# Two-branch MLP, complex attention over four states, interference and top layers

A Trainium2 kernel in raw Bass, and a series of changes to it. Each change is traced through the code, then its result is given.

The kernel runs as a sequence of phases, each with its own semaphores, and most of its matrix products split their operands into a high and a low float32r part and sum three products in PSUM. Phases hand intermediate tensors to one another through DRAM scratch such as `h_scr`, `s_scr` and `a_scr`. In `phase_attention` the 1024 tokens go by in 16 blocks of 64: blocks 0 and 1 are peeled and the rest run in a `Fori` loop, with block b's projections and scores interleaved with block b - 1's mixing and output projection. The tensor engine fills the eight PSUM banks, the scalar and vector engines empty them, and the sync queue moves the block inputs and outputs. Within the phase no engine follows another except through counted semaphores, whose thresholds are mostly written as a multiple of b plus an offset.

## The inputs

The reference program's inputs, by name, type and shape:

~~~text
r_x: float32 [1024, 2048]
ids: int32 [1024, 4]
tbl_0: float32 [1000000, 4]
tbl_1: float32 [10000, 4]
tbl_2: float32 [10000, 4]
tbl_3: float32 [100000, 4]
W_top1: float32 [2560, 512]
b_top1: float32 [512]
W_top2: float32 [512, 256]
b_top2: float32 [256]
W_top3: float32 [256, 1]
L0_rec_er_W1: float32 [2048, 2048]
L0_rec_er_b1: float32 [2048]
L0_rec_er_g1: float32 [2048]
L0_rec_er_be1: float32 [2048]
L0_rec_er_W2: float32 [2048, 2048]
L0_rec_er_b2: float32 [2048]
L0_rec_ei_W1: float32 [2048, 2048]
L0_rec_ei_b1: float32 [2048]
L0_rec_ei_g1: float32 [2048]
L0_rec_ei_be1: float32 [2048]
L0_rec_ei_W2: float32 [2048, 2048]
L0_rec_ei_b2: float32 [2048]
L0_rec_Wq_r: float32 [512, 512]
L0_rec_bq_r: float32 [512]
L0_rec_Wq_i: float32 [512, 512]
L0_rec_bq_i: float32 [512]
L0_rec_Wk_r: float32 [512, 512]
L0_rec_bk_r: float32 [512]
L0_rec_Wk_i: float32 [512, 512]
L0_rec_bk_i: float32 [512]
L0_rec_Wv_r: float32 [512, 512]
L0_rec_bv_r: float32 [512]
L0_rec_Wv_i: float32 [512, 512]
L0_rec_bv_i: float32 [512]
L0_rec_Wo_r: float32 [512, 512]
L0_rec_bo_r: float32 [512]
L0_rec_Wo_i: float32 [512, 512]
L0_rec_bo_i: float32 [512]
L0_rec_int_Wr: float32 [4, 512, 512]
L0_rec_int_Wi: float32 [4, 512, 512]
L0_rec_meas_Mr: float32 [512, 512]
L0_rec_meas_Mi: float32 [512, 512]
L0_rec_post_W: float32 [512, 512]
L0_rec_post_b: float32 [512]
L0_rec_post_g: float32 [512]
L0_rec_post_be: float32 [512]
~~~

## The kernel

This version passes the check below. Parts that the changes do not touch are left out, as marked.

~~~python
from contextlib import ExitStack
import concourse.bass as bass
import concourse.mybir as mybir
F32 = mybir.dt.float32
F32R = mybir.dt.float32r
BF16 = mybir.dt.bfloat16
U32 = mybir.dt.uint32
ACT = mybir.ActivationFunctionType
ALU = mybir.AluOpType
AX = mybir.AxisListType
P = 128
TOK = 1024
IN, HID, D, N, OUT = 2048, 2048, 512, 4, 512
H = 8
HD = D // H
TOP1, TOP2 = 512, 256
LN_EPS = 1e-5
TINY = 1e-8
W = 512
TT = TOK // P
BT = 64
GB = P // N
KI = IN // P
KD = D // P
CHUNKS_A = 2 * HID // W + 1
MT = N * D // P
RAW = 4
SPL = 4
COL_B2 = 4 * KI
COL_BC = 4 * KI + 2 * MT
COL_PG = COL_BC + 8 * KD
COL_PBE = COL_PG + KD
COL_BVH = COL_PBE + KD
NCOL = COL_BVH + H
PC_ATT, PC_INT, PC_TOP = 0, 8 * KD, 8 * KD + 2 * N * KD
N_TOP = 2 * KD + KD + KD + KD // 2
NPIECE = PC_TOP + N_TOP
def split3(mm, out, ahi, alo, bhi, blo, first, last):
    mm(out, ahi, bhi, start=first, stop=False)
    mm(out, ahi, blo, start=False, stop=False)
    return mm(out, alo, bhi, start=False, stop=last)
class Stage:
    def __init__(self, nc, tag):
        self.nc, self.tag, self.ctx, self.sems = nc, tag, ExitStack(), []
    def sb(self, name, shape, dt=F32):
        return self.ctx.enter_context(self.nc.sbuf_tensor(f"{self.tag}_{name}", shape, dt))
    def sem(self, name):
        made = self.ctx.enter_context(self.nc.semaphore(f"{self.tag}_{name}"))
        self.sems.append(made)
        return made
def phase_constants(nc, g):
    s = Stage(nc, "c")
    with s.ctx:
        zeroed = s.sem("zeroed")
        made = s.sem("made")
        cols_in = s.sem("cols_in")
        g.spent = [zeroed, made, cols_in]
        block = s.ctx.enter_context(nc.Block())
        @block.sync
        def _(sp):
            sp.dma_start(g.cols[:, :], g.cols_in).then_inc(cols_in, 16)
            sp.wait_ge(cols_in, 16)
        @block.gpsimd
        def _(pool):
            pool.memset(g.ident[:, :], 0.0).then_inc(zeroed, 1)
            pool.memset(g.mask[:, :, :], 0.0).then_inc(zeroed, 1)
            pool.memset(g.eps_ln[:, :], LN_EPS).then_inc(zeroed, 1)
            pool.memset(g.tiny[:, :], TINY).then_inc(zeroed, 1)
            pool.memset(g.tiny_hd[:, :], TINY / HD).then_inc(zeroed, 1)
            pool.memset(g.none[:, :], 0.0).then_inc(zeroed, 1)
            pool.wait_ge(zeroed, 6)
            pool.affine_select(out=g.ident[:, :], in_=g.ident[:, :], compare_op=ALU.not_equal, fill=1.0, base=0,
                               pattern=[[-1, P]], channel_multiplier=1).then_inc(made, 1)
            for q in range(N):
                pool.wait_ge(made, q + 1)
                pool.affine_select(out=g.mask[:, :, :], in_=g.mask[:, :, :], compare_op=ALU.not_equal, fill=1.0,
                                   base=-GB * q, pattern=[[0, N], [-1, GB]], channel_multiplier=1).then_inc(made, 1)
            pool.wait_ge(made, N + 1)
def phase_first_layers(nc, g):
    s = Stage(nc, "a")
    XRAW = 4
    with s.ctx:
        xraw = s.sb("xraw", [P, XRAW, TOK])
        xhi = s.sb("xhi", [P, KI, TOK], F32R)
        xlo = s.sb("xlo", [P, KI, TOK], F32R)
        wraw = s.sb("wraw", [P, RAW, W])
        whi = s.sb("whi", [P, SPL, W], F32R)
        wlo = s.sb("wlo", [P, SPL, W], F32R)
        bias = s.sb("bias", [P, CHUNKS_A * W])
        hst = s.sb("hst", [P, TT, W])
        bias_in = s.sem("bias_in")
        w_loaded = [s.sem(f"w_loaded{i}") for i in range(RAW)]
        x_loaded = [s.sem(f"x_loaded{i}") for i in range(XRAW)]
        stored = [s.sem(f"stored{i}") for i in range(TT)]
        x_hi = s.sem("x_hi")
        x_split = s.sem("x_split")
        w_hi = s.sem("w_hi")
        w_split = s.sem("w_split")
        w_used = s.sem("w_used")
        bank_full = s.sem("bank_full")
        bank_read = s.sem("bank_read")
        stats_done = s.sem("stats_done")
        g.spent += [x_hi, x_split, w_hi, w_split, w_used, bank_full, bank_read, stats_done]
        block = s.ctx.enter_context(nc.Block())
        @block.sync
        def _(sp):
            sp.dma_start(bias[:, :], g.row1.rearrange("c n -> (c n)").partition_broadcast(P)).then_inc(bias_in, 16)
            with sp.Fori(0, CHUNKS_A) as c:
                for k in range(KI):
                    sp.wait_ge(w_split, c * KI + (k + 1))
                    sp.dma_start(wraw[:, k % RAW, :], g.w_first[c, k]).then_inc(w_loaded[k % RAW], 16)
        @block.gpsimd
        def _(pool):
            for k in range(KI):
                if k >= XRAW:
                    pool.wait_ge(x_split, k - XRAW + 1)
                pool.dma_start(xraw[:, k % XRAW, :], g.x_t[k]).then_inc(x_loaded[k % XRAW], 16)
            with pool.Fori(0, CHUNKS_A) as c:
                for t in range(TT):
                    pool.wait_ge(bank_read, c * TT + (TT + t + 1))
                    pool.dma_start(g.h_scr[c, t], hst[:, t, :]).then_inc(stored[t], 16)
            for t in range(TT):
                pool.wait_ge(stored[t], 16 * CHUNKS_A)
            pool.wait_ge(stats_done, TT * CHUNKS_A)
        @block.scalar
        def _(act):
            def w_high(c, k):
                act.wait_ge(w_loaded[k % RAW], c * (16 * KI // RAW) + 16 * (k // RAW + 1))
                act.wait_ge(w_used, c * KI + (k + 1))
                act.activation(whi[:, k % SPL, :], wraw[:, k % RAW, :], ACT.Copy).then_inc(w_hi, 1)
            for k in range(KI):
                act.wait_ge(x_loaded[k % XRAW], 16 * (k // XRAW + 1))
                act.activation(xhi[:, k, :], xraw[:, k % XRAW, :], ACT.Copy).then_inc(x_hi, 1)
                w_high(0, k)
            with act.Fori(1, CHUNKS_A) as c:
                for k in range(KI):
                    w_high(c, k)
        @block.vector
        def _(dve):
            def w_low(c, k):
                dve.wait_ge(w_hi, c * KI + (k + 1))
                dve.tensor_tensor(wlo[:, k % SPL, :], wraw[:, k % RAW, :], whi[:, k % SPL, :].bitcast(F32),
                                  ALU.subtract).then_inc(w_split, 1)
            def evacuate(c):
                for t in range(TT):
                    dve.wait_ge(bank_full, c * TT + (t + 1))
                    dve.wait_ge(stored[t], c * 16)
                    dve.wait_ge(stats_done, c * TT)
                    dve.tensor_tensor(hst[:, t, :], g.ps[:, t, :], bias[:, bass.ts(c, W)],
                                      ALU.add).then_inc(bank_read, 1)
                for t in range(TT):
                    dve.wait_ge(bank_read, c * TT + (TT + t + 1))
                    dve.bn_stats(g.stats[:, bass.ds(c * TT + t, 1), :], hst[:, t, :]).then_inc(stats_done, 1)
            dve.sem_inc(w_split, RAW)
            for k in range(KI):
                dve.wait_ge(x_hi, k + 1)
                dve.tensor_tensor(xlo[:, k, :], xraw[:, k % XRAW, :], xhi[:, k, :].bitcast(F32),
                                  ALU.subtract).then_inc(x_split, 1)
                w_low(0, k)
            dve.wait_ge(bias_in, 16)
            AHEAD = 3
            for k in range(AHEAD):
                w_low(1, k)
            evacuate(0)
            with dve.Fori(1, CHUNKS_A - 1) as c:
                for k in range(AHEAD, KI):
                    w_low(c, k)
                for k in range(AHEAD):
                    w_low(c + 1, k)
                evacuate(c)
            for k in range(AHEAD, KI):
                w_low(CHUNKS_A - 1, k)
            evacuate(CHUNKS_A - 1)
        @block.tensor
        def _(pe):
            pe.sem_inc(w_used, SPL)
            pe.sem_inc(bank_read, TT)
            with pe.Fori(0, CHUNKS_A) as c:
                for k in range(KI):
                    pe.wait_ge(x_split, k + 1)
                    pe.wait_ge(w_split, c * KI + (RAW + k + 1))
                    for t in range(TT):
                        if k == 0:
                            pe.wait_ge(bank_read, c * TT + (t + 1))
                        m = split3(pe.matmul, g.ps[:, t, :], xhi[:, k, t * P:(t + 1) * P], xlo[:, k, t * P:(t + 1) * P],
                                   whi[:, k % SPL, :], wlo[:, k % SPL, :], k == 0, k == KI - 1)
                        if k == KI - 1 and t < TT - 1:
                            m.then_inc(bank_full, 1)
                    if k < KI - 1:
                        m.then_inc(w_used, 1)
                m.then_inc(bank_full, 1)
                pe.drain().then_inc(w_used, 1)
def phase_second_layers(nc, g):
    s = Stage(nc, "b")
    CH, ST = 8, 8
    HW = 256
    AHEAD = 3
    with s.ctx:
# ... lines 199 to 232 left out
        def _(sp):
            with sp.Fori(0, 2 * CH) as c:
                for j in range(ST):
                    sp.wait_ge(w_split, c * ST + (j + 1))
                    sp.dma_start(wraw[:, j % RAW, :], g.w_second[c, j]).then_inc(w_loaded[j % RAW], 16)
        @block.gpsimd
        def _(pool):
            def load_h(br, j):
                pool.wait_ge(turned, br * KI + (2 * j + 2))
                src = g.h_scr[br * 4 + j // 2, :, :, (j % 2) * HW:(j % 2) * HW + HW]
                pool.dma_start(hl[:, j % 2, :, :], src.rearrange("t p f -> p t f")).then_inc(h_loaded[j % 2], 16)
            for old in g.spent:
                pool.sem_clear(old)
            load_h(0, 0)
            load_h(0, 1)
            for br in range(2):
                for j in range(2, ST):
                    load_h(br, j)
                if br == 0:
                    load_h(1, 0)
                    load_h(1, 1)
                with pool.Fori(0, KD) as k:
                    for pair in range(2):
                        for half in range(2):
                            for h, t, done, sent in ((0, shi, s_hi, st_hi), (1, slo, s_split, st_lo)):
                                pool.wait_ge(done, br * (4 * CH) + k * 8 + (4 * pair + 2 * half + 2 + 4 * h))
                                dst = g.s_scr.rearrange(
                                        "e h c p k n b -> p e h c k (n b)")[
                                    :, br:br + 1, h, half * (W // GB):(half + 1) * (W // GB), bass.ds(k, 1),
                                    2 * pair * GB:2 * pair * GB + 2 * GB]
                                pool.dma_start(dst.rearrange("p e c k x -> p (e c k) x"),
                                               t[:, half, :, :, :].bitcast(F32).rearrange("p c n b -> p c (n b)")).then_inc(
                                                   sent[half], 16)
            for half in range(2):
                pool.wait_ge(st_hi[half], 16 * 2 * CH)
                pool.wait_ge(st_lo[half], 16 * 2 * CH)
        @block.scalar
        def _(act):
            def w_high(c, j):
                act.wait_ge(w_loaded[j % RAW], c * (16 * ST // RAW) + 16 * (j // RAW + 1))
                act.wait_ge(w_used, c * ST + (j + 1))
                act.activation(whi[:, j % SPL, :, :].rearrange("p a n -> p (a n)"), wraw[:, j % RAW, :],
                               ACT.Copy).then_inc(w_hi, 1)
            def s_high(br, c):
                for b in range(4):
# ... lines 278 to 288 left out
            for br in range(2):
                for j in range(ST):
                    w_high(br * CH, j)
                    for k in (2 * j, 2 * j + 1):
                        act.wait_ge(turned, br * KI + (4 + k + 1))
                        act.wait_ge(g_split, br * KI + (k + 1))
                        if k == 0:
                            act.wait_ge(w_used, br * (CH * ST) + SPL)
                        act.activation(gf[:, k % 2, :], g.ps[:, 2 * (k % 2):2 * (k % 2) + 2, :].rearrange("p a n -> p (a n)"),
                                       ACT.Gelu, bias=gain_shift(br, 1, k),
# ... lines 299 to 314 left out
        def _(dve):
            def w_low(c, j):
                dve.wait_ge(w_hi, c * ST + (j + 1))
                dve.tensor_tensor(wlo[:, j % SPL, :, :].rearrange("p a n -> p (a n)"), wraw[:, j % RAW, :],
                                  whi[:, j % SPL, :, :].bitcast(F32).rearrange("p a n -> p (a n)"),
                                  ALU.subtract).then_inc(w_split, 1)
            def chunk_bias(cc):
                dve.tensor_copy(b2[:, :], g.cols[:, bass.ds(cc * 2 + COL_B2, 2)]).then_inc(b2_ready, 1)
# ... lines 323 to 377 left out
        def _(pe):
            def turn(br, k):
                pe.wait_ge(h_normed, br * ST + (k // 2 + 1))
                pe.wait_ge(gelu_done, br * KI + (k + 1))
                for t in range(TT):
                    m = pe.transpose(g.ps[:, 2 * (k % 2) + t // 4, (t % 4) * P:(t % 4 + 1) * P],
                                     hl[:, (k // 2) % 2, t, (k % 2) * P:(k % 2 + 1) * P], g.ident[:, :])
                m.then_inc(turned, 1)
            def multiply(cc, j, br=None):
                pe.wait_ge(w_split, cc * ST + (RAW + j + 1))
                if br is not None:
                    pe.wait_ge(g_split, br * KI + (2 + 2 * j + 2))
# ... lines 390 to 401 left out
                if j == ST - 1:
                    pe.drain().then_inc(w_used, 1)
                else:
                    mm.then_inc(w_used, 1)
            pe.sem_inc(w_used, SPL)
            pe.sem_inc(turned, 4)
# ... lines 408 to 425 left out
def phase_attention(nc, g):
    s = Stage(nc, "t")
    NB = TOK // BT
    C = N * BT
    NG = BT // GB
    GH = NG * 2
    NP = 8 * KD
    TR = 6
    M_Q, M_K, M_V, M_O = 0, 2, 4, 6
    with s.ctx:
# ... lines 436 to 457 left out
        w_loaded = [s.sem(f"w_loaded{i}") for i in range(TR)]
        w_hi = s.sem("w_hi")
        w_split = s.sem("w_split")
        s_loaded = [s.sem(f"s_loaded{e}") for e in range(2)]
        projected = s.sem("projected")
        q_read = s.sem("q_read")
        k_read = s.sem("k_read")
        v_full = s.sem("v_full")
        v_read = s.sem("v_read")
        scored = s.sem("scored")
        squared = s.sem("squared")
        summed = s.sem("summed")
        masked = s.sem("masked")
# ... lines 471 to 487 left out
        block = s.ctx.enter_context(nc.Block())
        b_q = g.ps[:, 0, :]
        b_k = g.ps[:, 1:3, :]
        b_sc = g.ps[:, 3:5, :]
        b_pm = g.ps[:, 5, :]
        b_vo = g.ps[:, 6:8, :]
        def raw(i):
            i %= TR
            if i < 2:
                return wraw[:, i, :]
            return at[:, (i - 2) // 2, (i - 2) % 2].rearrange("p e c -> p (e c)").bitcast(F32)
        def half(h):
            return slice(h * HD, (h + 1) * HD)
        def bcol(mat, m, rows=slice(0, P)):
            return g.cols[rows, COL_BC + mat * KD + m:COL_BC + mat * KD + m + 1]
# ... lines 503 to 506 left out
        def blocks(eng, body):
            body(0, True)
            body(1, False)
            with eng.Fori(2, NB) as b:
                body(b, False)
        @block.sync
        def _(sp):
            def load_s(b, e):
                for h in range(2):
                    src = g.s_scr[e, h].rearrange("c p k n b -> p c (k n b)")[:, bass.ds(b * NG, NG), :]
                    sp.dma_start(sx[:, e, h, :, :, :].bitcast(F32).rearrange("p g k c -> p g (k c)"),
                                 src).then_inc(s_loaded[e], 16)
            def store(b):
                for m in range(KD):
                    sp.wait_ge(a_split, b * 8 + (2 * m + 2))
                    for e in range(2):
                        for h, t in enumerate((ahi, alo)):
                            dst = g.a_scr.rearrange("b n p v k t -> b v k p n t")[bass.ds(b, 1), 2 * e + h, m]
                            sp.dma_start(dst.rearrange("o p n t -> p (o n) t"), t[:, m % 2, e, :].bitcast(F32).rearrange(
                                "p (n t) -> p n t", n=N)).then_inc(stored[m % 2], 16)
            def reload(b):
                sp.wait_ge(projected, b * 8 + 8)
                for e in range(2):
                    sp.wait_ge(v_full, b * 4 + (2 * e + 2))
                    load_s(b + 1, e)
            for i in range(2):
                sp.sem_inc(stored[i], 64)
            load_s(0, 0)
            load_s(0, 1)
            for i in range(NP):
                if i >= TR:
                    sp.wait_ge(w_split, i - TR + 1)
                sp.dma_start(raw(i), g.w_pieces[PC_ATT + i]).then_inc(w_loaded[i % TR], 16)
            reload(0)
            reload(1)
            store(0)
            with sp.Fori(2, NB - 1) as b:
                reload(b)
                store(b - 1)
            store(NB - 2)
            store(NB - 1)
            for i in range(2):
                sp.wait_ge(stored[i], 64 * (2 * NB + 1))
        @block.scalar
        def _(act):
            def q_evac(b, m):
# ... lines 553 to 555 left out
                for e in range(2):
                    for h in range(2):
                        ins = act.activation(qs[half(e), m % 2, h, :], b_q[half(h), e * C:(e + 1) * C], ACT.Identity,
                                             bias=bcol(M_Q + e, m, half(h)))
                    ins.then_inc(q_read, 1)
            def square(b, m):
                for h in range(2):
# ... lines 563 to 571 left out
            def o_high(b, m):
# ... lines 573 to 575 left out
                for e in range(2):
                    for h in range(2):
                        x = COL_BVH + 2 * m + h
                        ins = act.activation(ohi[half(h), m, e, :], b_pm[half(e), h * C:(h + 1) * C], ACT.Identity,
                                             bias=g.cols[half(e), x:x + 1])
                    ins.then_inc(o_hi, 1)
            def v_evac(b, i):
                act.wait_ge(v_full, b * 4 + (i + 1))
                if not isinstance(b, int) or b >= 1:
                    act.wait_ge(mixed, b * 4)
                act.activation(v[:, i % 2, :, i // 2, :], b_vo[:, i % 2, :].rearrange("p (h d) -> p h d", h=H),
                               ACT.Copy).then_inc(v_read, 1)
            def magnitude(b):
                act.wait_ge(picked, b * 4 + 4)
                if not isinstance(b, int) or b >= 1:
                    act.wait_ge(dif_done, b)
                act.activation(mag[:, :, :, :], mg2[:, :, :, :], ACT.Sqrt, scale=1.0 / HD,
                               bias=g.tiny_hd[:, :]).then_inc(mag_done, 1)
            def exponent(b):
                act.wait_ge(dif_done, b + 1)
                if not isinstance(b, int) or b >= 1:
                    act.wait_ge(pd_made, b * 4)
                act.activation(ex[:, :, :, :], dif[:, :, :, :], ACT.Exp).then_inc(exp_done, 1)
            def a_high(b, m):
                act.wait_ge(wo_full, b * 4 + (m + 1))
                act.wait_ge(stored[m % 2], b * 128 + 64 * (m // 2 + 1))
                for e in range(2):
                    act.activation(by_state(ahi[:, m % 2, e, :]), by_group(b_vo[:, m % 2, e * C:(e + 1) * C]), ACT.Identity,
                                   bias=bcol(M_O + e, m)).then_inc(a_hi, 1)
            def pieces(i0, i1):
                for i in range(i0, i1):
                    act.wait_ge(w_loaded[i % TR], 16 * (i // TR + 1))
                    act.activation(whi[:, i, :], raw(i), ACT.Copy).then_inc(w_hi, 1)
            def body(b, first):
                q_evac(b, 0)
# ... lines 611 to 620 left out
                        pieces(M_O * KD, NP)
                if not first:
                    pt_evac(b - 1, KD - 1)
                square(b, KD - 1)
                if not first:
                    o_high(b - 1, KD - 1)
                v_evac(b, 0)
                magnitude(b)
                v_evac(b, 1)
                exponent(b)
                v_evac(b, 2)
                v_evac(b, 3)
                if not first:
                    for m in range(KD):
                        a_high(b - 1, m)
            pieces(0, M_V * KD)
            blocks(act, body)
            for m in range(KD):
# ... lines 639 to 642 left out
        @block.vector
        def _(dve):
            def k_evac(b, m):
                if not isinstance(b, int) or 4 * b + m >= 2:
                    dve.wait_ge(scored, b * 8 + (2 * m - 2))
                dve.wait_ge(projected, b * 8 + (2 * m + 2))
                for e, part, at_half, sign in ((0, 0, 0, 1), (0, 1, 1, 1), (1, 0, 1, 1), (1, 1, 0, -1)):
                    for h in range(2):
                        ins = dve.tensor_scalar(ks[half(at_half), m % 2, h, part, :], b_k[half(h), m % 2, e * C:(e + 1) * C],
                                                bcol(M_K + e, m, half(h)), float(sign), ALU.add, ALU.mult)
                    ins.then_inc(k_read, 1)
            def pick(b, m):
                dve.wait_ge(squared, b * 8 + (2 * m + 2))
                if not isinstance(b, int) or 4 * b + m >= 1:
                    dve.wait_ge(picked, b * 4 + m)
                sqv = sq[:, :, :].rearrange("p h (a c) -> p a h c", a=2)
                dve.tensor_tensor(m2[:, :].rearrange("p (h c) -> p h c", h=2), sqv[:, 0], sqv[:, 1], ALU.add).then_inc(summed, 1)
                sqv = m2[:, :].rearrange("p (g c) -> p g c", g=GH)
                mask = g.mask[:, :, :].rearrange("p n b -> p (n b)").unsqueeze(1).to_broadcast([P, GH, P])
                dve.wait_ge(summed, b * 4 + (m + 1))
                dve.tensor_tensor(sqv, sqv, mask, ALU.mult).then_inc(masked, 1)
                dve.wait_ge(masked, b * 4 + (m + 1))
                if not isinstance(b, int) or b >= 1:
                    dve.wait_ge(mag_done, b)
                dve.tensor_reduce(mg2[:, m, :, :].rearrange("p g n -> p (g n)"),
                                  m2[:, :].rearrange("p (x b) -> p x b", b=GB), AX.X, ALU.add).then_inc(picked, 1)
            def shift(b):
                dve.wait_ge(mag_done, b + 1)
                if not isinstance(b, int) or b >= 1:
                    dve.wait_ge(dif_done, b)
                dve.tensor_reduce(top[:, :, :].rearrange("p k g -> p (k g)"),
                                  mag[:, :, :, :].rearrange("p k g n -> p (k g) n"), AX.X, ALU.max).then_inc(top_done, 1)
                dve.wait_ge(top_done, b + 1)
                dve.tensor_tensor(dif[:, :, :, :].rearrange("p k g n -> p (k g) n"),
                                  mag[:, :, :, :].rearrange("p k g n -> p (k g) n"),
                                  top[:, :, :].rearrange("p k g -> p (k g)").unsqueeze(2).to_broadcast([P, KD * GH, N]),
                                  ALU.subtract).then_inc(dif_done, 1)
            def total(b):
                dve.wait_ge(exp_done, b + 1)
                dve.tensor_reduce(tot[:, :, :].rearrange("p k g -> p (k g)"),
                                  ex[:, :, :, :].rearrange("p k g n -> p (k g) n"), AX.X, ALU.add).then_inc(tot_done, 1)
                dve.wait_ge(tot_done, b + 1)
                if not isinstance(b, int) or b >= 1:
                    dve.wait_ge(pd_made, b * 4)
                dve.reciprocal(inv[:, :, :].rearrange("p k g -> p (k g)"),
                               tot[:, :, :].rearrange("p k g -> p (k g)")).then_inc(inv_done, 1)
            def spread(b, m):
                dve.wait_ge(inv_done, b + 1)
                if not isinstance(b, int) or 4 * b + m >= 1:
                    dve.wait_ge(p_turned, b * 4 + m)
                for x in range(GH):
                    ins = dve.scalar_tensor_tensor(
                        out=pd[:, x, :, :], in0=ex[:, m, x, :].unsqueeze(2).to_broadcast([P, N, GB]),
                        scalar=inv[:, m, x:x + 1], in1=g.mask[:, :, :], op0=ALU.mult, op1=ALU.mult)
                ins.then_inc(pd_made, 1)
            def o_low(b, m):
                dve.wait_ge(o_hi, b * 8 + (2 * m + 2))
                for e in range(2):
                    for h in range(2):
                        ins = dve.scalar_tensor_tensor(
                            out=olo[half(h), m, e, :], in0=b_pm[half(e), h * C:(h + 1) * C],
                            scalar=bcol(M_V + e, m, half(h)), in1=ohi[half(h), m, e, :].bitcast(F32),
                            op0=ALU.add, op1=ALU.subtract)
                    ins.then_inc(o_split, 1)
            def a_low(b, m):
                dve.wait_ge(stored[m % 2], b * 128 + 64 * (m // 2 + 1))
                dve.wait_ge(a_hi, b * 8 + (2 * m + 2))
                for e in range(2):
                    for gr in range(NG):
                        ins = dve.scalar_tensor_tensor(
                            out=by_state(alo[:, m % 2, e, :])[:, gr], in0=by_group(b_vo[:, m % 2, e * C:(e + 1) * C])[:, gr],
                            scalar=bcol(M_O + e, m), in1=by_state(ahi[:, m % 2, e, :].bitcast(F32))[:, gr],
                            op0=ALU.add, op1=ALU.subtract)
                    ins.then_inc(a_split, 1)
            def pieces(i0, i1):
                for i in range(i0, i1):
                    dve.wait_ge(w_hi, i + 1)
                    dve.tensor_tensor(wlo[:, i, :], raw(i), whi[:, i, :].bitcast(F32),
                                      ALU.subtract).then_inc(w_split, 1)
            def body(b, first):
                k_evac(b, 0)
                for m in range(1, KD):
                    k_evac(b, m)
                    pick(b, m - 1)
                    if not first:
                        spread(b - 1, m)
                        o_low(b - 1, m - 1)
                    if first and m == 1:
                        pieces(M_V * KD, M_O * KD)
                    if first and m == 3:
                        pieces(M_O * KD, NP)
                pick(b, KD - 1)
                if not first:
                    o_low(b - 1, KD - 1)
# ... lines 737 to 751 left out
        def _(pe):
            def project(b, m, i):
                pe.wait_ge(w_split, (M_Q, M_K)[i] * KD + 2 * KD)
                if i == 0:
                    if not isinstance(b, int) or 4 * b + m >= 1:
                        pe.wait_ge(q_read, b * 8 + 2 * m)
                elif not isinstance(b, int) or 4 * b + m >= 2:
                    pe.wait_ge(k_read, b * 16 + (4 * m - 4))
                out = b_q if i == 0 else b_k[:, m % 2, :]
                for e in range(2):
                    pe.wait_ge(s_loaded[e], b * 32 + 32)
                    for k in range(KD):
                        w = ((M_Q, M_K)[i] + e) * KD + k
                        mm = split3(pe.matmul, out[:, e * C:(e + 1) * C], whi[:, w, m * P:(m + 1) * P],
                                    wlo[:, w, m * P:(m + 1) * P], sx[:, e, 0, :, k, :], sx[:, e, 1, :, k, :],
                                    k == 0, k == KD - 1)
                mm.then_inc(projected, 1)
            def values(b, i):
                pe.wait_ge(w_split, M_O * KD)
                e, gr = i // 2, i % 2
                if i >= 2:
                    pe.wait_ge(v_read, b * 4 + (i - 1))
                elif not isinstance(b, int) or b >= 2:
                    pe.wait_ge(a_split, b * 8 - (10 - 2 * i))
                elif b == 1:
                    pe.wait_ge(v_read, 3 + i)
                for k in range(KD):
                    w = (M_V + e) * KD + k
                    mm = split3(pe.matmul, b_vo[:, i % 2, :], sx[:, e, 0, gr, k, :], sx[:, e, 1, gr, k, :],
                                whi[:, w, :], wlo[:, w, :], k == 0, k == KD - 1)
                mm.then_inc(v_full, 1)
            def score(b, m):
                pe.wait_ge(q_read, b * 8 + (2 * m + 2))
                pe.wait_ge(k_read, b * 16 + (4 * m + 4))
                for h in range(2):
                    if not isinstance(b, int) or 4 * b + m >= 1:
                        pe.wait_ge(squared, b * 8 + (2 * m - 1 + h))
                    for gr in range(NG):
                        cols = slice(gr * P, (gr + 1) * P)
                        out = b_sc[:, h, :].rearrange("p (a g c) -> p a g c", a=2, g=NG)[:, :, gr]
                        mm = pe.matmul(out, qs[:, m % 2, h, cols], ks[:, m % 2, h, :, cols], start=True, stop=True)
                    mm.then_inc(scored, 1)
            def turn(b, m):
                pe.wait_ge(pd_made, b * 4 + (m + 1))
                if not isinstance(b, int) or 4 * b + m >= 1:
                    pe.wait_ge(o_split, b * 8 + 2 * m)
                for x in range(GH):
                    mm = pe.transpose(b_pm[:, x * P:(x + 1) * P],
                                      pd[:, x, :, :].rearrange("p n b -> p (n b)"), g.ident[:, :])
                mm.then_inc(p_turned, 1)
            def mix(b, m):
                pe.wait_ge(pt_read, b * 4 + (m + 1))
                pe.wait_ge(v_read, b * 4 + 4)
                for h in range(2):
                    for gr in range(NG):
                        x = h * NG + gr
                        mm = pe.matmul(b_pm[:, x * P:(x + 1) * P],
                                       v[:, gr, 2 * m + h, :, :].rearrange("p e d -> p (e d)"),
                                       ptl[:, m % 2, x * P:(x + 1) * P], start=True, stop=True)
                mm.then_inc(mixed, 1)
            def project_out(b, alone=False):
                pe.wait_ge(w_split, NP)
                pe.wait_ge(o_split, b * 8 + 8)
                for m in range(KD):
                    if m < 2 and alone:
                        pe.wait_ge(a_split, b * 8 - (2 - 2 * m))
                    elif m < 2:
                        pe.wait_ge(v_read, b * 4 + (4 + 3 + m))
                    else:
                        pe.wait_ge(a_split, b * 8 + (2 * m - 2))
                    for e in range(2):
                        for k in range(KD):
                            w = (M_O + e) * KD + k
                            mm = split3(pe.matmul, b_vo[:, m % 2, e * C:(e + 1) * C], whi[:, w, m * P:(m + 1) * P],
                                        wlo[:, w, m * P:(m + 1) * P], ohi[:, k, e, :], olo[:, k, e, :],
                                        k == 0, k == KD - 1)
                    mm.then_inc(wo_full, 1)
            def body(b, first):
                project(b, 0, 0)
                project(b, 0, 1)
                for m in range(1, KD):
                    project(b, m, 0)
                    if not first:
                        turn(b - 1, m - 1)
                    project(b, m, 1)
                    score(b, m - 1)
                    if not first:
                        mix(b - 1, m - 1)
                if not first:
                    turn(b - 1, KD - 1)
                values(b, 0)
                score(b, KD - 1)
                if not first:
                    mix(b - 1, KD - 1)
                for i in range(1, 4):
                    values(b, i)
                if not first:
                    project_out(b - 1)
            blocks(pe, body)
            for m in range(KD):
                turn(NB - 1, m)
                mix(NB - 1, m)
            project_out(NB - 1, True)
def phase_interfere(nc, g):
    s = Stage(nc, "i")
    NP = 2 * N * KD
    TR = 2 * N
    LEAST = 1e-34
    FLOOR = 2e-38
    HELPED = [(0, 1), (0, 2), (1, 2)]
    STEPS = N + 1 + 3 * 2 + 3 * 4 + 1
    with s.ctx:
# ... lines 864 to 908 left out
        def _(sp):
            def load(t, n):
                sp.wait_ge(a_used, t * N + (n + 1))
                for half in range(P // BT):
                    src = g.a_scr[bass.ds(t * (P // BT) + half, 1), n].rearrange("o p v k t -> p (o v k) t")
                    sp.dma_start(ax[:, n % 2, :, :, half * BT:(half + 1) * BT].bitcast(F32).rearrange(
                        "p v k t -> p (v k) t"), src).then_inc(a_loaded[n % 2], 16)
            def store(t):
                sp.wait_ge(scaled, t + 1)
                sp.dma_start(g.sup_scr[bass.ds(t, 1)].rearrange("o p a n -> p (o a n)"),
                             sup[:, :, :].rearrange("p a n -> p (a n)")).then_inc(stored, 16)
            sp.dma_start(ids[:, :, :], g.ids.rearrange("(t p) f -> p t f", p=P)).then_inc(ids_in, 16)
            load(0, 0)
            for i in range(NP):
                if i >= TR:
                    sp.wait_ge(w_split, i - TR + 1)
                sp.dma_start(raw[:, i % TR, :], g.w_pieces[PC_INT + i]).then_inc(w_loaded[i % TR], 16)
                if i == 2 * KD:
                    load(0, 1)
            load(0, 2)
            load(0, 3)
            for n in range(N):
                load(1, n)
            with sp.Fori(2, TT) as t:
                for n in range(N):
                    load(t, n)
                store(t - 2)
            store(TT - 2)
            store(TT - 1)
            sp.wait_ge(stored, 16 * TT)
# ... lines 939 to 1001 left out
            def magnitude(t, n):
                act.wait_ge(summed, t * N + (n + 1))
                act.activation(zero[:, n, :], mag[:, n, :], ACT.Relu, scale=-1.0 / LEAST, bias=k01[:, 1:2])
                act.activation(mag[:, n, :], mag[:, n, :], ACT.Sqrt, bias=k01[:, 0:1]).then_inc(mag_done, 1)
# ... lines 1006 to 1130 left out
        def _(pe):
            pe.sem_inc(a_used, 2)
            pe.sem_inc(unit, 2 * N)
            with pe.Fori(0, TT) as t:
                for n in range(N):
                    pe.wait_ge(w_split, (n + 1) * 2 * KD)
                    pe.wait_ge(a_loaded[n % 2], t * 64 + (n // 2) * 32 + 32)
                    pe.wait_ge(unit, t * 8 + (2 * n + 2))
                    for part in range(2):
                        if part == 0:
                            pe.wait_ge(negated, t * 8 + (2 * n + 2))
                        for x in range(2):
                            for k in range(KD):
                                w = (2 * n + (x if part == 0 else 1 - x)) * KD + k
                                a = ax[:, n % 2, :, k, :]
                                hi, lo = ((a[:, 0], a[:, 1]), (ng[:, n % 2, 0, k, :], ng[:, n % 2, 1, k, :]) if part == 0
                                          else (a[:, 2], a[:, 3]))[x]
                                mm = split3(pe.matmul, g.ps[:, part * N + n, :], hi, lo, whi[:, w, :], wlo[:, w, :],
                                            x == 0 and k == 0, x == 1 and k == KD - 1)
                        mm.then_inc(multiplied, 1)
                    pe.drain().then_inc(a_used, 1)
def phase_top(nc, g):
    s = Stage(nc, "e")
    R = 256
    NB, NT = TOK // R, R // P
    NP, TR = N_TOP, 8
# ... lines 1157 to 1225 left out
        def _(sp):
            def body(t):
                sp.wait_ge(s_turned, t * 4)
                sp.dma_start(sup[:, :, :, :, :].rearrange("p t a k n -> p t (a k n)"),
                             g.sup_scr[bass.ds(t * NT, NT)].rearrange("t p a n -> p t (a n)")).then_inc(sup_in, 16)
                sp.wait_ge(r_turned, t * 2)
                sp.dma_start(tx[:, :, :], g.h_scr[CHUNKS_A - 1, bass.ds(t * NT, NT)].rearrange(
                    "t p n -> p t n")).then_inc(tx_in, 16)
            body(0)
            for i in range(NP):
                if i >= TR:
                    sp.wait_ge(w_split, i - TR + 1)
                sp.dma_start(wraw[:, i % TR, :], g.w_pieces[PC_TOP + i]).then_inc(w_loaded[i % TR], 16)
            sp.dma_start(row[:, :], g.row2.rearrange("o n -> (o n)").partition_broadcast(P)).then_inc(row_in, 16)
            with sp.Fori(1, NB) as t:
                body(t)
            sp.wait_ge(y_done, NB)
            sp.dma_start(g.out.rearrange("(t p) o -> p (t o)", p=P), y[:, :], allow_slow_non_contiguous=True).then_inc(out_done, 16)
            sp.wait_ge(out_done, 16)
        @block.gpsimd
        def _(pool):
            def negate(t):
                pool.wait_ge(s_split, t * 4 + 4)
                pool.wait_ge(measured, t * 4)
                for n, x in ((nhi, shi), (nlo, slo)):
                    pool.tensor_tensor(flat(n), g.none[:, :].to_broadcast([P, KD * R]), flat(x[:, 1].bitcast(F32)),
                                       ALU.subtract).then_inc(negated, 1)
            negate(0)
            with pool.Fori(1, NB) as t:
                negate(t)
# ... lines 1256 to 1295 left out
            def pieces(i0, i1):
                for i in range(i0, i1):
                    act.wait_ge(w_loaded[i % TR], 16 * (i // TR + 1))
                    act.activation(whi[:, i, :], wraw[:, i % TR, :], ACT.Copy).then_inc(w_hi, 1)
# ... lines 1300 to 1445 left out
            def turn(src, bank, done):
                for q in range(2):
                    for k in (2 * q, 2 * q + 1):
                        for i in range(NT):
                            mm = pe.transpose(g.ps[:, bank + q, (k % 2) * R + i * P:(k % 2) * R + (i + 1) * P],
                                              src[:, i, k * P:(k + 1) * P], g.ident[:, :])
                    mm.then_inc(done, 1)
# ... lines 1453 to 1492 left out
def build(nc, g):
    with ExitStack() as ctx:
        g.ps = ctx.enter_context(nc.psum_tensor("banks", [P, 8, W], F32))
        g.cols = ctx.enter_context(nc.sbuf_tensor("cols", [P, NCOL], F32))
        g.ident = ctx.enter_context(nc.sbuf_tensor("ident", [P, P], F32))
        g.mask = ctx.enter_context(nc.sbuf_tensor("mask", [P, N, GB], F32))
        g.eps_ln = ctx.enter_context(nc.sbuf_tensor("eps_ln", [P, 1], F32))
        g.tiny = ctx.enter_context(nc.sbuf_tensor("tiny", [P, 1], F32))
        g.none = ctx.enter_context(nc.sbuf_tensor("none", [P, 1], F32))
        g.tiny_hd = ctx.enter_context(nc.sbuf_tensor("tiny_hd", [P, 1], F32))
        phase_constants(nc, g)
        with nc.sbuf_tensor("stats", [P, CHUNKS_A * TT, 6], F32) as g.stats:
# ... lines 1505 to 1524 left out
    def cols(v):
        return v.reshape(-1, P).T
# ... lines 1527 to 1547 left out
def program(nc, arrays):
    def tensor(name):
        v = arrays[name]
        return nc.dram_tensor(name, v.shape, mybir.dt.from_np(v.dtype), kind="ExternalInput").ap()
# ... lines 1552 to 1556 left out
    g.out = nc.dram_tensor("out", (TOK, 1), F32, kind="ExternalOutput").ap()
    g.h_scr = nc.dram_tensor("h_scr", (CHUNKS_A, TT, P, W), F32, kind="Internal").ap()
    g.s_scr = nc.dram_tensor("s_scr", (2, 2, TOK // GB, P, KD, N, GB), F32, kind="Internal").ap()
    g.a_scr = nc.dram_tensor("a_scr", (TOK // BT, N, P, 4, KD, BT), F32, kind="Internal").ap()
    g.sup_scr = nc.dram_tensor("sup_scr", (TT, P, 2, D), F32, kind="Internal").ap()
# ... lines 1562 to 1572 left out
~~~

## The check

Each version is built for the chip and then run in the instruction-level simulator with its race detector on. The run must end, and the outputs must be finite and agree with the reference within bounds. A version can fail by a data race (a PSUM bank conflict among them), a semaphore race, a deadlock, NaN or inf, wrong values, a read of memory that it has not written, or a refusal by the build. The simulator fills memory that was never written with NaN and refuses most reads of bytes that still belong to an earlier tile.

## Change 1, to the kernel above

~~~diff
--- before.py
+++ after.py
@@ -668,8 +668,6 @@
                                   m2[:, :].rearrange("p (x b) -> p x b", b=GB), AX.X, ALU.add).then_inc(picked, 1)
             def shift(b):
                 dve.wait_ge(mag_done, b + 1)
-                if not isinstance(b, int) or b >= 1:
-                    dve.wait_ge(dif_done, b)
                 dve.tensor_reduce(top[:, :, :].rearrange("p k g -> p (k g)"),
                                   mag[:, :, :, :].rearrange("p k g n -> p (k g) n"), AX.X, ALU.max).then_inc(top_done, 1)
                 dve.wait_ge(top_done, b + 1)
@@ -682,8 +680,6 @@
                 dve.tensor_reduce(tot[:, :, :].rearrange("p k g -> p (k g)"),
                                   ex[:, :, :, :].rearrange("p k g n -> p (k g) n"), AX.X, ALU.add).then_inc(tot_done, 1)
                 dve.wait_ge(tot_done, b + 1)
-                if not isinstance(b, int) or b >= 1:
-                    dve.wait_ge(pd_made, b * 4)
                 dve.reciprocal(inv[:, :, :].rearrange("p k g -> p (k g)"),
                                tot[:, :, :].rearrange("p k g -> p (k g)")).then_inc(inv_done, 1)
             def spread(b, m):
~~~

The change deletes two waits on the vector engine in phase_attention: the one on dif_done in shift and the one on pd_made in total. Two things are to be checked: whether the tensor_reduce into top still follows the previous block's subtract that reads top, and whether the reciprocal into inv still follows the previous block's last spread that reads inv.

`shift(b)` still opens with `dve.wait_ge(mag_done, b + 1)`. On the scalar engine `magnitude(b)` runs `act.wait_ge(dif_done, b)` for every block from 1 on, ahead of the activation that carries `.then_inc(mag_done, 1)`. A block adds one to mag_done and one to dif_done, and dif_done is raised by the subtract that reads top. Count b + 1 of mag_done therefore appears only after the subtract of block b - 1 has completed, and the `tensor_reduce` into top follows that read. Block 0 has no earlier subtract.

`total(b)` keeps `dve.wait_ge(exp_done, b + 1)` ahead of both its instructions. `exponent(b)` runs `act.wait_ge(pd_made, b * 4)` for b >= 1, before the activation that raises exp_done. `spread` raises pd_made once per call, on the last of its GH = 4 instructions, and `turn` counts four calls a block, so 4b includes the last spread of block b - 1. Its reads of inv are over when exp_done reaches b + 1, and the reciprocal comes behind that wait.

Verdict: it passes the check.

Result: the version passed the check.

## Change 2, to the kernel above

~~~diff
--- before.py
+++ after.py
@@ -461,7 +461,7 @@
         s_loaded = [s.sem(f"s_loaded{e}") for e in range(2)]
         projected = s.sem("projected")
         q_read = s.sem("q_read")
-        k_read = s.sem("k_read")
+        k_read = [s.sem(f"k_read{h}") for h in range(2)]
         v_full = s.sem("v_full")
         v_read = s.sem("v_read")
         scored = s.sem("scored")
@@ -491,6 +491,8 @@
         b_sc = g.ps[:, 3:5, :]
         b_pm = g.ps[:, 5, :]
         b_vo = g.ps[:, 6:8, :]
+        b_val = [b_vo[:, 0, :], b_vo[:, 1, :], b_q, b_k[:, 0, :]]
+        K_PARTS = ((0, 0, 0, 1), (0, 1, 1, 1), (1, 0, 1, 1), (1, 1, 0, -1))
         def raw(i):
             i %= TR
             if i < 2:
@@ -583,7 +585,7 @@
                 act.wait_ge(v_full, b * 4 + (i + 1))
                 if not isinstance(b, int) or b >= 1:
                     act.wait_ge(mixed, b * 4)
-                act.activation(v[:, i % 2, :, i // 2, :], b_vo[:, i % 2, :].rearrange("p (h d) -> p h d", h=H),
+                act.activation(v[:, i % 2, :, i // 2, :], b_val[i].rearrange("p (h d) -> p h d", h=H),
                                ACT.Copy).then_inc(v_read, 1)
             def magnitude(b):
                 act.wait_ge(picked, b * 4 + 4)
@@ -624,12 +626,10 @@
                 square(b, KD - 1)
                 if not first:
                     o_high(b - 1, KD - 1)
-                v_evac(b, 0)
+                for i in range(4):
+                    v_evac(b, i)
                 magnitude(b)
-                v_evac(b, 1)
                 exponent(b)
-                v_evac(b, 2)
-                v_evac(b, 3)
                 if not first:
                     for m in range(KD):
                         a_high(b - 1, m)
@@ -646,11 +646,11 @@
                 if not isinstance(b, int) or 4 * b + m >= 2:
                     dve.wait_ge(scored, b * 8 + (2 * m - 2))
                 dve.wait_ge(projected, b * 8 + (2 * m + 2))
-                for e, part, at_half, sign in ((0, 0, 0, 1), (0, 1, 1, 1), (1, 0, 1, 1), (1, 1, 0, -1)):
-                    for h in range(2):
+                for h in range(2):
+                    for e, part, at_half, sign in K_PARTS:
                         ins = dve.tensor_scalar(ks[half(at_half), m % 2, h, part, :], b_k[half(h), m % 2, e * C:(e + 1) * C],
                                                 bcol(M_K + e, m, half(h)), float(sign), ALU.add, ALU.mult)
-                    ins.then_inc(k_read, 1)
+                    ins.then_inc(k_read[h], 1)
             def pick(b, m):
                 dve.wait_ge(squared, b * 8 + (2 * m + 2))
                 if not isinstance(b, int) or 4 * b + m >= 1:
@@ -722,11 +722,12 @@
             def body(b, first):
                 k_evac(b, 0)
                 for m in range(1, KD):
-                    k_evac(b, m)
-                    pick(b, m - 1)
                     if not first:
                         spread(b - 1, m)
+                    k_evac(b, m)
+                    if not first:
                         o_low(b - 1, m - 1)
+                    pick(b, m - 1)
                     if first and m == 1:
                         pieces(M_V * KD, M_O * KD)
                     if first and m == 3:
@@ -756,7 +757,10 @@
                     if not isinstance(b, int) or 4 * b + m >= 1:
                         pe.wait_ge(q_read, b * 8 + 2 * m)
                 elif not isinstance(b, int) or 4 * b + m >= 2:
-                    pe.wait_ge(k_read, b * 16 + (4 * m - 4))
+                    for h in range(2):
+                        pe.wait_ge(k_read[h], b * 4 + (m - 1))
+                if m == 0 and not (isinstance(b, int) and b == 0):
+                    pe.wait_ge(v_read, b * 4 - (1 - i))
                 out = b_q if i == 0 else b_k[:, m % 2, :]
                 for e in range(2):
                     pe.wait_ge(s_loaded[e], b * 32 + 32)
@@ -769,20 +773,24 @@
             def values(b, i):
                 pe.wait_ge(w_split, M_O * KD)
                 e, gr = i // 2, i % 2
-                if i >= 2:
-                    pe.wait_ge(v_read, b * 4 + (i - 1))
+                if i == 2:
+                    pe.wait_ge(q_read, b * 8 + 8)
+                elif i == 3:
+                    for h in range(2):
+                        pe.wait_ge(k_read[h], b * 4 + 3)
                 elif not isinstance(b, int) or b >= 2:
                     pe.wait_ge(a_split, b * 8 - (10 - 2 * i))
                 elif b == 1:
-                    pe.wait_ge(v_read, 3 + i)
+                    pe.wait_ge(v_read, 1 + i)
                 for k in range(KD):
                     w = (M_V + e) * KD + k
-                    mm = split3(pe.matmul, b_vo[:, i % 2, :], sx[:, e, 0, gr, k, :], sx[:, e, 1, gr, k, :],
+                    mm = split3(pe.matmul, b_val[i], sx[:, e, 0, gr, k, :], sx[:, e, 1, gr, k, :],
                                 whi[:, w, :], wlo[:, w, :], k == 0, k == KD - 1)
                 mm.then_inc(v_full, 1)
             def score(b, m):
                 pe.wait_ge(q_read, b * 8 + (2 * m + 2))
-                pe.wait_ge(k_read, b * 16 + (4 * m + 4))
+                for h in range(2):
+                    pe.wait_ge(k_read[h], b * 4 + (m + 1))
                 for h in range(2):
                     if not isinstance(b, int) or 4 * b + m >= 1:
                         pe.wait_ge(squared, b * 8 + (2 * m - 1 + h))
@@ -816,7 +824,7 @@
                     if m < 2 and alone:
                         pe.wait_ge(a_split, b * 8 - (2 - 2 * m))
                     elif m < 2:
-                        pe.wait_ge(v_read, b * 4 + (4 + 3 + m))
+                        pe.wait_ge(v_read, b * 4 + (5 + m))
                     else:
                         pe.wait_ge(a_split, b * 8 + (2 * m - 2))
                     for e in range(2):
@@ -831,20 +839,21 @@
                 project(b, 0, 1)
                 for m in range(1, KD):
                     project(b, m, 0)
+                    project(b, m, 1)
                     if not first:
                         turn(b - 1, m - 1)
-                    project(b, m, 1)
                     score(b, m - 1)
                     if not first:
                         mix(b - 1, m - 1)
+                values(b, 0)
+                values(b, 1)
                 if not first:
                     turn(b - 1, KD - 1)
-                values(b, 0)
                 score(b, KD - 1)
                 if not first:
                     mix(b - 1, KD - 1)
-                for i in range(1, 4):
-                    values(b, i)
+                values(b, 2)
+                values(b, 3)
                 if not first:
                     project_out(b - 1)
             blocks(pe, body)
~~~

The change puts values 2 and 3 in b_q and b_k[:, 0, :], splits k_read by half, and reorders attention work on three engines. Two things are to be checked: whether each write by project or values to those banks follows the last read by q_evac, k_evac or v_evac, and whether the reordered bodies never wait on one another in a cycle.

`q_evac` raises q_read twice per call, `v_evac` raises v_read once, and `k_evac` raises each k_read[h] once. `values(b, 2)` awaits q_read 8b + 8, which includes q_evac(b, 3). `values(b, 3)` awaits 4b + 3 on both halves, which includes k_evac(b, 2), the block's last k_evac to read `b_k[:, 0, :]`. In return `project(b, 0, 0)` awaits v_read 4b - 1 and `project(b, 0, 1)` awaits 4b, behind v_evac(b - 1, 2) and v_evac(b - 1, 3). On b_vo each bank now has one v_evac reader a block, v_evac(b, m), which the v_read 4b + 1 + m of project_out(b - 1) covers, as the 1 + i of values(1, i) covers v_evac(0, i). Every overwrite follows its last reader.

In round m, `project(b, m, 1)` needs k_evac(b, m - 2), and `turn(b - 1, m - 1)` needs spread(b - 1, m - 1) and o_low(b - 1, m - 2). The vector engine issues all three before its round m. There spread(b - 1, m) needs that turn, k_evac(b, m) needs that project, and o_low and pick await o_hi and squared, signals about the round's mix and score. `v_evac` needs mixed 4b, and mix(b - 1, 3) stands before `values(b, 2)`. Each wait points to earlier work, so no circle closes.

Verdict: it passes the check.

Result: the version passed the check.

## Change 3, on top of change 1

~~~diff
--- before.py
+++ after.py
@@ -41,20 +41,17 @@
     return mm(out, alo, bhi, start=False, stop=last)
 class Stage:
     def __init__(self, nc, tag):
-        self.nc, self.tag, self.ctx, self.sems = nc, tag, ExitStack(), []
+        self.nc, self.tag, self.ctx = nc, tag, ExitStack()
     def sb(self, name, shape, dt=F32):
         return self.ctx.enter_context(self.nc.sbuf_tensor(f"{self.tag}_{name}", shape, dt))
     def sem(self, name):
-        made = self.ctx.enter_context(self.nc.semaphore(f"{self.tag}_{name}"))
-        self.sems.append(made)
-        return made
+        return self.ctx.enter_context(self.nc.semaphore(f"{self.tag}_{name}"))
 def phase_constants(nc, g):
     s = Stage(nc, "c")
     with s.ctx:
         zeroed = s.sem("zeroed")
         made = s.sem("made")
         cols_in = s.sem("cols_in")
-        g.spent = [zeroed, made, cols_in]
         block = s.ctx.enter_context(nc.Block())
         @block.sync
         def _(sp):
@@ -88,19 +85,18 @@
         wlo = s.sb("wlo", [P, SPL, W], F32R)
         bias = s.sb("bias", [P, CHUNKS_A * W])
         hst = s.sb("hst", [P, TT, W])
-        bias_in = s.sem("bias_in")
-        w_loaded = [s.sem(f"w_loaded{i}") for i in range(RAW)]
         x_loaded = [s.sem(f"x_loaded{i}") for i in range(XRAW)]
-        stored = [s.sem(f"stored{i}") for i in range(TT)]
         x_hi = s.sem("x_hi")
         x_split = s.sem("x_split")
+        w_loaded = [s.sem(f"w_loaded{i}") for i in range(RAW)]
         w_hi = s.sem("w_hi")
         w_split = s.sem("w_split")
         w_used = s.sem("w_used")
         bank_full = s.sem("bank_full")
         bank_read = s.sem("bank_read")
         stats_done = s.sem("stats_done")
-        g.spent += [x_hi, x_split, w_hi, w_split, w_used, bank_full, bank_read, stats_done]
+        bias_in = s.sem("bias_in")
+        stored = [s.sem(f"stored{i}") for i in range(TT)]
         block = s.ctx.enter_context(nc.Block())
         @block.sync
         def _(sp):
@@ -241,8 +237,6 @@
                 pool.wait_ge(turned, br * KI + (2 * j + 2))
                 src = g.h_scr[br * 4 + j // 2, :, :, (j % 2) * HW:(j % 2) * HW + HW]
                 pool.dma_start(hl[:, j % 2, :, :], src.rearrange("t p f -> p t f")).then_inc(h_loaded[j % 2], 16)
-            for old in g.spent:
-                pool.sem_clear(old)
             load_h(0, 0)
             load_h(0, 1)
             for br in range(2):
@@ -653,8 +647,6 @@
                     ins.then_inc(k_read, 1)
             def pick(b, m):
                 dve.wait_ge(squared, b * 8 + (2 * m + 2))
-                if not isinstance(b, int) or 4 * b + m >= 1:
-                    dve.wait_ge(picked, b * 4 + m)
                 sqv = sq[:, :, :].rearrange("p h (a c) -> p a h c", a=2)
                 dve.tensor_tensor(m2[:, :].rearrange("p (h c) -> p h c", h=2), sqv[:, 0], sqv[:, 1], ALU.add).then_inc(summed, 1)
                 sqv = m2[:, :].rearrange("p (g c) -> p g c", g=GH)
~~~

The change drops g.spent, its sem_clear loop and the sems list, reorders semaphore creation in phase_first_layers, and removes pick's wait on picked. Two things are to be checked: whether every semaphore of every phase starts from the value its waits assume without the clears, and whether pick's write to m2 is ordered after the previous pick's tensor_reduce that reads m2.

`g.spent` named semaphores of phase_constants and phase_first_layers alone, and gpsimd cleared them inside phase_second_layers, where the printed sync body does not wait for it. Phase a's `w_loaded`, `x_loaded`, `stored` and `bias_in` were never listed. No printed wait of a later phase names a cleared handle; each phase takes its own from `s.sem`. Whether those all start from zero without the clears is left open here.

`pick` writes m2, multiplies it in place and reads it in the `tensor_reduce` that raises picked. Between pick(0, 0) and pick(0, 1) stands `pieces(M_V * KD, M_O * KD)`; its wait for piece 23 passes through a load that awaits w_split 18, which covers the first reduce.

Ahead of pick(0, 2)'s write come projected 8, scored 4 and squared 6. Their scores use k_evac(0, 2) and earlier, issued before pick(0, 1), and the wait on masked covers only that pick's multiply. The Trainium skill's page "VectorE: DVE Perf Modes" calls the drain between instructions no fence for data. Nothing shows the reduce of pick(0, 1) complete when the next add overwrites m2.

Verdict: it fails with a data race.

Result: the version failed with a data race.

~~~text
RaceCondition: Single-core race (core 0)
WRITE(t_m2) without proper synchronization with prior op READ(t_m2) which is DVE instruction #743, but this WRITE is only synchronized with DVE instructions through #742.
Prior Instruction I-5213 : DVE TensorReduce wait:S[t_masked]>=2 out=[dt.float32@t_mg2_set+16:[[64, 128], [1, 16]]] in=[dt.float32@t_m2_set:[[512, 128], [32, 16], [1, 32]]] op=AluOpType.add axis=AxisListType.X  update:S[t_picked]++1
Current Instruction I-5225 : DVE TensorTensor wait:S[t_squared]>=6 out=[dt.float32@t_m2_set:[[512, 128], [1, 512]]] in=[dt.float32@t_sq_set:[[1024, 128], [512, 2], [1, 256]], dt.float32@t_sq_set+256:[[1024, 128], [512, 2], [1, 256]]] op=AluOpType.add  update:S[t_summed]++1
~~~

## Change 4, on top of change 2

~~~diff
--- before.py
+++ after.py
@@ -773,18 +773,15 @@
             def values(b, i):
                 pe.wait_ge(w_split, M_O * KD)
                 e, gr = i // 2, i % 2
-                if i == 2:
-                    pe.wait_ge(q_read, b * 8 + 8)
-                elif i == 3:
-                    for h in range(2):
-                        pe.wait_ge(k_read[h], b * 4 + 3)
+                if i >= 2:
+                    pe.wait_ge(v_read, b * 4 + (i - 1))
                 elif not isinstance(b, int) or b >= 2:
                     pe.wait_ge(a_split, b * 8 - (10 - 2 * i))
                 elif b == 1:
-                    pe.wait_ge(v_read, 1 + i)
+                    pe.wait_ge(v_read, 3 + i)
                 for k in range(KD):
                     w = (M_V + e) * KD + k
-                    mm = split3(pe.matmul, b_val[i], sx[:, e, 0, gr, k, :], sx[:, e, 1, gr, k, :],
+                    mm = split3(pe.matmul, b_vo[:, i % 2, :], sx[:, e, 0, gr, k, :], sx[:, e, 1, gr, k, :],
                                 whi[:, w, :], wlo[:, w, :], k == 0, k == KD - 1)
                 mm.then_inc(v_full, 1)
             def score(b, m):
~~~

The change returns values to the two banks of b_vo for all four indices, with v_read waits, and leaves v_evac and project_out as they are. Two things are to be checked: whether v_evac reads through b_val[i] the bank that values filled for that index, and whether project_out's v_read wait covers the last v_evac of each b_vo bank it overwrites.

`b_val` is `[b_vo[:, 0, :], b_vo[:, 1, :], b_q, b_k[:, 0, :]]`, and `v_evac` copies `b_val[i]`, while `values` now writes `b_vo[:, i % 2, :]`. For i = 0 and 1 the two name one bank. For i = 2, `values` fills the first b_vo bank and `v_evac` copies b_q, last written by project(b, 3, 0). For i = 3 it copies `b_k[:, 0, :]`, last written by project(b, 2, 1). These copies go to `v[:, i % 2, :, i // 2, :]`, the e = 1 slice, so `mix` takes query and key projections for half of v in every block. The reads are still ordered: the next block's first two projects await v_read 4b + 3 and 4b + 4.

`project_out(b - 1)` awaits v_read 4b + 1 + m, which covers v_evac(b, m). That call is the last reader of `b_vo[:, m, :]`, since indices 2 and 3 read elsewhere, so the wait holds. What it overwrites is values(b, 2 + m), which nothing has read. The run ends with no race, and the outputs carry the wrong e = 1 values.

Verdict: it gives wrong values.

Result: the version gave wrong values.

~~~text
output 0 (1024, 1): relative error 7.543e-02 (under 2e-2 is asked for); farthest at (148, 0): 0.17873752117156982 for 0.09262895584106445
~~~

## Change 5, to the kernel above

~~~diff
--- before.py
+++ after.py
@@ -682,8 +682,6 @@
                 dve.tensor_reduce(tot[:, :, :].rearrange("p k g -> p (k g)"),
                                   ex[:, :, :, :].rearrange("p k g n -> p (k g) n"), AX.X, ALU.add).then_inc(tot_done, 1)
                 dve.wait_ge(tot_done, b + 1)
-                if not isinstance(b, int) or b >= 1:
-                    dve.wait_ge(pd_made, b * 4)
                 dve.reciprocal(inv[:, :, :].rearrange("p k g -> p (k g)"),
                                tot[:, :, :].rearrange("p k g -> p (k g)")).then_inc(inv_done, 1)
             def spread(b, m):
~~~

The change deletes total's wait on pd_made, which stood before the reciprocal into inv. Two things are to be checked: whether exponent's own wait on pd_made reaches total through exp_done for every block after the first, peeled or looped, and whether the previous block's last spread has finished reading inv when the reciprocal overwrites it.

`exponent(b)` tests `if not isinstance(b, int) or b >= 1:` and then runs `act.wait_ge(pd_made, b * 4)`, the same test and count that `total` loses. `blocks` peels b = 0 and b = 1 as integers and passes a loop value from 2 on. The wait is absent only in block 0, is 4 in block 1, and is emitted for every looped block. It stands ahead of the activation with `.then_inc(exp_done, 1)`, one per block. `total(b)` begins with `dve.wait_ge(exp_done, b + 1)`, which only exponent(b) can satisfy, so pd_made has reached 4b by then.

`spread(b - 1, m)` reads inv as the scalar of four `scalar_tensor_tensor` instructions, x from 0 to GH - 1, and raises pd_made on the last of them. `turn` asks for `b * 4 + (m + 1)`, four calls a block, so count 4b includes spread(b - 1, 3). The vector queue is strict FIFO, and the increment fires when that last instruction completes. The reciprocal stands behind exp_done, so inv is overwritten after its last read; block 0 has no earlier reader.

Verdict: it passes the check.

Result: the version passed the check.

## Change 6, to the kernel above

~~~diff
--- before.py
+++ after.py
@@ -816,7 +816,7 @@
                     if m < 2 and alone:
                         pe.wait_ge(a_split, b * 8 - (2 - 2 * m))
                     elif m < 2:
-                        pe.wait_ge(v_read, b * 4 + (4 + 3 + m))
+                        pe.wait_ge(v_read, b * 4 + (5 + m))
                     else:
                         pe.wait_ge(a_split, b * 8 + (2 * m - 2))
                     for e in range(2):
@@ -831,9 +831,9 @@
                 project(b, 0, 1)
                 for m in range(1, KD):
                     project(b, m, 0)
+                    project(b, m, 1)
                     if not first:
                         turn(b - 1, m - 1)
-                    project(b, m, 1)
                     score(b, m - 1)
                     if not first:
                         mix(b - 1, m - 1)
~~~

The change lowers the v_read count that project_out awaits for its first two outputs and issues project(b, m, 1) before turn(b - 1, m - 1). Two things are to be checked: whether the lower count still covers the last v_evac of each b_vo bank that project_out overwrites, and whether the new tensor-engine order leaves no cycle with k_evac, spread and o_low.

`values(1, i)` fills `b_vo[:, i % 2, :]`, so the first b_vo bank is read by v_evac(1, 0) and again by v_evac(1, 2), which raise v_read to 5 and 7. The tensor body of block 1 ends in `project_out(0)`, whose m = 0 now asks for v_read 5. The preceding `values(1, 3)` asks for 6, and the o_split and w_split waits concern other buffers. With v_evac(1, 1) done, project_out(0) is therefore free to write that bank.

The scalar engine then has exponent(1) ahead of v_evac(1, 2). The latter waits for v_full 7 and mixed 4, both raised before project_out(0). Its read and the output matmuls are unordered on PSUM bank 6, and the values it was to copy can be overwritten. For m = 1 the count 6 misses v_evac(1, 3) likewise.

The new order closes no circle: `project(b, m, 1)` needs k_evac(b, m - 2), and `turn(b - 1, m - 1)` needs spread(b - 1, m - 1) and o_low(b - 1, m - 2), all from earlier vector rounds. The conflict on bank 6 decides.

Verdict: it fails with a data race.

Result: the version failed with a data race.

~~~text
PsumBankConflict: PSUM bank conflict (core 0): Activation READ(banks) and the earlier PE WRITE(banks) both use PSUM bank 6, partitions 0-31, and nothing orders them: the earlier instruction is PE instruction #7335 and engine Activation is only synchronized with PE instructions through #7316. Two engines may not access one 2048-byte PSUM bank within the same 32-partition quadrant at the same time, reads included and whether or not their bytes overlap (here partitions 0-127 on PE and 0-127 on Activation): the bank is one single-ported RAM per partition and the hardware does not arbitrate. On trn2 the NEFF runs to completion and NRT reports TRAINIUM_NC_ERROR_TYPE_PSUM_COLLISION (NRT_EXEC_COMPLETED_WITH_ERR, code 1004), a colliding read can return corrupted data and a colliding Activation or DVE write is mostly dropped; measured for every pairing of a PE write, an Activation read or write and a DVE read or write in one block, clean across quadrants and across banks. Order the two with a semaphore wait, or put them on different banks. (neuron-cc's scheduler fences such pairs, in a pass concourse does not run; Tile serializes the accesses to each PSUM bank.)
[cut]
~~~

## Change 7, on top of change 2

~~~diff
--- before.py
+++ after.py
@@ -824,7 +824,7 @@
                     if m < 2 and alone:
                         pe.wait_ge(a_split, b * 8 - (2 - 2 * m))
                     elif m < 2:
-                        pe.wait_ge(v_read, b * 4 + (5 + m))
+                        pe.wait_ge(v_read, b * 4 + (4 + 3 + m))
                     else:
                         pe.wait_ge(a_split, b * 8 + (2 * m - 2))
                     for e in range(2):
@@ -839,9 +839,9 @@
                 project(b, 0, 1)
                 for m in range(1, KD):
                     project(b, m, 0)
-                    project(b, m, 1)
                     if not first:
                         turn(b - 1, m - 1)
+                    project(b, m, 1)
                     score(b, m - 1)
                     if not first:
                         mix(b - 1, m - 1)
~~~

The change raises the v_read count that project_out awaits for its first two outputs and issues turn(b - 1, m - 1) between the two project calls. Two things are to be checked: whether v_read can reach the higher count without waiting on project_out itself, and whether this tensor-engine order leaves no cycle with the vector engine's spread, k_evac, o_low and pick.

`project_out(b - 1)` now asks for v_read 4b + 3 and 4b + 4, which v_evac(b, 2) and v_evac(b, 3) raise. Those calls wait for v_full 4b + 3 and 4b + 4, raised by values(b, 2) and values(b, 3), and for mixed 4b, raised by mix(b - 1, 3). All three stand before project_out(b - 1) in the tensor body. On the scalar engine the four `v_evac` calls precede `a_high`, which waits for the wo_full of project_out(b - 1). The count is reached without project_out, and it includes v_evac(b, m), the last reader of `b_vo[:, m, :]`.

In round m, `turn(b - 1, m - 1)` asks for spread(b - 1, m - 1) and o_low(b - 1, m - 2), which the vector engine issues before its round m. spread(b - 1, m) then needs this turn. `project(b, m, 1)` follows the turn and asks for k_evac(b, m - 2), also earlier; k_evac(b, m) needs that project and score(b, m - 2). After them score and mix release squared and o_hi for pick and o_low. No wait points forward, so no cycle exists.

Verdict: it passes the check.

Result: the version passed the check.
